# A change to a kernel

A Trainium2 kernel in raw Bass. Each change is traced through the code before it is run; then its result is given, and at the end why.

## The inputs

From the reference program:

~~~python
kernel_name = 'mk_early_fusion_embed_d4_tok_img768_r4_b00562'
~~~

The reference program's inputs, by name, type and shape:

~~~text
x: float32 [16, 3, 84, 84]
x_txt: int32 [16, 77]
L0_tok_conv_w: float32 [192, 3, 16, 16]
L0_tok_conv_b: float32 [192]
L0_tok_pos_table: float32 [1024, 192]
L0_txt_token_embeddings: float32 [50257, 192]
L0_attn_position_embeds: float32 [511, 192]
L0_attn_Wq: float32 [4, 48, 192]
L0_attn_Wk: float32 [4, 48, 192]
L0_attn_bk: float32 [768]
L0_attn_Wv: float32 [4, 48, 48]
L0_attn_bv: float32 [192]
L0_attn_r_kernel: float32 [192, 12, 64]
L0_attn_r_w_bias: float32 [12, 64]
L0_attn_r_r_bias: float32 [12, 64]
L0_attn_Wo: float32 [192, 192]
L0_attn_bo: float32 [192]
L0_attn_gamma: float32 [192]
L0_attn_beta: float32 [192]
L0_ffn_slots: float32 [64, 192]
L0_ffn_scale: float32 [64]
L0_ffn_fc1_weight: float32 [64, 192, 768]
L0_ffn_fc1_bias: float32 [64, 768]
L0_ffn_fc2_weight: float32 [64, 768, 192]
L0_ffn_fc2_bias: float32 [64, 192]
L0_ffn_norm_weight: float32 [192]
L1_attn_ln1_g: float32 [192]
L1_attn_ln1_b: float32 [192]
L1_attn_in_proj_w: float32 [192, 768]
L1_attn_conv_w: float32 [384, 4]
L1_attn_conv_b: float32 [384]
L1_attn_out_proj_w: float32 [384, 192]
L1_attn_ln2_g: float32 [192]
L1_attn_ln2_b: float32 [192]
L1_attn_qkv_w: float32 [192, 576]
L1_attn_qkv_b: float32 [576]
L1_attn_attn_proj_w: float32 [192, 192]
L1_attn_attn_proj_b: float32 [192]
L1_attn_ln3_g: float32 [192]
L1_attn_ln3_b: float32 [192]
L1_attn_ffn1_w: float32 [192, 768]
L1_attn_ffn1_b: float32 [768]
L1_attn_ffn2_w: float32 [768, 192]
L1_attn_ffn2_b: float32 [192]
L1_ffn_router_w: float32 [8, 192]
L1_ffn_w1: float32 [8, 512, 192]
L1_ffn_w2: float32 [8, 192, 512]
L2_attn_w_q: float32 [192, 768]
L2_attn_w_k: float32 [192, 768]
L2_attn_w_v: float32 [192, 768]
L2_attn_w_o: float32 [768, 192]
L2_attn_b_o: float32 [192]
L2_ffn_in_weight: float32 [768, 192]
L2_ffn_in_bias: float32 [768]
L2_ffn_out_weight: float32 [768, 192]
L3_attn_W_qkv: float32 [192, 576]
L3_attn_b_qkv: float32 [576]
L3_ffn_router_w: float32 [8, 192]
L3_ffn_w1: float32 [8, 192, 768]
L3_ffn_b1: float32 [8, 768]
L3_ffn_w2: float32 [8, 768, 192]
L3_ffn_b2: float32 [8, 192]
~~~

## The kernel

This version passes the check below. Parts that the changes do not touch are left out, as marked.

~~~python
from contextlib import ExitStack, contextmanager
import numpy as np
import concourse.bass as bass
from concourse import mybir
F32 = mybir.dt.float32
I32 = mybir.dt.int32
ACT = mybir.ActivationFunctionType
ALU = mybir.AluOpType
AX = mybir.AxisListType
NB = 16
T = 102
NPATCH = 25
# ... lines 13 to 52 left out
SBANKS, TBANKS, OBANKS, XBANKS, FBANKS = (0, 1), (2, 3), (4, 5), (6, 7), (2, 3, 6, 7)
# ... lines 54 to 92 left out
def build(nc, t, out, scratch, flat, notes):
# ... lines 94 to 96 left out
    with ctx:
        def sb(name, shape, dt=F32):
            return ctx.enter_context(nc.sbuf_tensor(name, shape, dt))
# ... lines 100 to 177 left out
        XS = [V[:].rearrange("p (b d) -> p b d", b=NB), SLOTS[0:T, 0:NB * D].rearrange("p (b d) -> p b d", b=NB)]
# ... lines 179 to 187 left out
        ident = sb("ident", [128, 128])
# ... lines 189 to 248 left out
        POS = [a0(T, HEADS, T) for _ in range(2)]
# ... lines 250 to 280 left out
        psum = [ctx.enter_context(nc.psum_tensor(f"bank{k}", [128, 512], F32)) for k in range(8)]
# ... lines 282 to 289 left out
        signal("patches_loaded", "ids_loaded", "words_loaded", "words_behind", "w0_loaded", "w1_loaded", "w2_loaded",
# ... lines 291 to 305 left out
               "bias_loaded", *(f"{w}_{x}{j}" for w in ("fc1", "fc2") for x in ("loaded", "used") for j in range(QRING)),
# ... lines 307 to 321 left out
        PROJBANK = OBANKS[1]
        SCORES, VALUES = (SBANKS + XBANKS[:1], SBANKS), (OBANKS[:1] + XBANKS[1:], OBANKS[:1])
# ... lines 324 to 339 left out
        def _(sp):
# ... lines 341 to 366 left out
            with at.loop(sp, NG) as g:
# ... lines 368 to 384 left out
                for _ in range(2):
# ... lines 386 to 470 left out
        def _(pool):
# ... lines 472 to 478 left out
            step(pool.memset(ident[:], 0.0))
            step(pool.affine_select(out=ident[:], in_=ident[:], compare_op=ALU.not_equal, fill=1.0, base=0,
# ... lines 481 to 500 left out
            def powers(n):
                for _ in range(n):
# ... lines 503 to 544 left out
            pool.tensor_copy(PICK.rearrange("p (s c) -> p s c", s=NSLOT), ident[0:NSLOT, 0:NSLOT].unsqueeze(2).to_broadcast([NSLOT, NSLOT, 32])
# ... lines 546 to 634 left out
        def _(dve):
# ... lines 636 to 642 left out
            def full(k):
                dve.wait_ge(sem[f"bank_full{k}"], at.take(f"bank_full{k}"))
                return psum[k]
# ... lines 646 to 654 left out
            def passed(banks, n=1):
                for _ in range(n):
# ... lines 657 to 699 left out
            def minima(n, pos):
                k = SCORES[pos][n % len(SCORES[pos])]
                dve.wait_ge(sem["scores_ready"], at.take("scores_ready"))
                scores = psum[k][0:T, 0:TU].rearrange("p (h t) -> p h t", h=HPU)
# ... lines 704 to 721 left out
            def attention(dv, pos, finish, between=None):
                for s in range(STEPS + 1):
                    n = s - 6
                    if 0 <= n < UNITS and av_filled(dv, n % UPB):
                        tile, k = 3 * av_place(dv, HPU * (n % UPB))[3], VALUES[pos][fill_of(dv, n) % len(VALUES[pos])]
                        dve.wait_ge(sem["values_ready"], at.take("values_ready"))
                        src = psum[k][:, 0:3 * T].rearrange("p (k t) -> p k t", k=3)
# ... lines 729 to 739 left out
            def values(v, dv, bias):
                per = 2 * D // dv
                v5 = by_head(dv)
                for first in range(0, GB * HEADS, per):
                    k = at.bank(OBANKS)
# ... lines 745 to 753 left out
            def pairs(consume):
                for first in range(0, GB, 2):
                    k = at.bank(OBANKS)
# ... lines 757 to 761 left out
            for k in SBANKS + OBANKS:
# ... lines 763 to 779 left out
            for g in range(NG):
                k = at.bank(OBANKS)
# ... lines 782 to 904 left out
            def slot_scores(g):
                k = at.bank(OBANKS)
# ... lines 907 to 910 left out
            def slot_minima(g):
                k = at.bank(SBANKS)
                dve.wait_ge(sem["scores_ready"], at.take("scores_ready"))
                o = psum[k][0:NSLOT, 0:TG].rearrange("p (b t) -> p b t", b=GB)
# ... lines 915 to 933 left out
            def hidden_columns():
                for half in range(2):
                    k = at.bank(SBANKS)
                    src = full(k)[:, 0:3 * 128].rearrange("p (f c) -> p f c", f=3)
                    free(dve.tensor_copy(HS[:, 3 * half:3 * half + 3, :], src), k)
            def slot_outputs():
                k = at.bank(OBANKS)
                free(dve.tensor_copy(YR, full(k)[:, 0:D]), k)
            def output_columns(q):
                k = at.bank(OBANKS)
# ... lines 944 to 955 left out
            for first in range(0, NB, 2):
                k = at.bank(OBANKS)
# ... lines 958 to 969 left out
            def convolve(g):
                for c in range(CT3):
                    dve.wait_ge(sem["gated"], at.take("gated"))
                    k = at.bank(SBANKS)
# ... lines 974 to 1019 left out
            def logits(g):
                k = at.bank(OBANKS)
# ... lines 1022 to 1054 left out
            def places(between=None):
# ... lines 1056 to 1058 left out
                k = at.bank(OBANKS)
# ... lines 1060 to 1086 left out
                k = at.bank(OBANKS)
                free(dve.tensor_copy(TABLE, full(k)[0:HALVES, 0:TILE // 2]), k)
                k = at.bank(OBANKS)
# ... lines 1090 to 1097 left out
            def experts(biases=None):
# ... lines 1099 to 1101 left out
                def turned_rows(i):
                    k = at.bank(SBANKS)
                    free(dve.tensor_copy(XTG[i % 2], full(k)[:, 0:2 * TILE]), k)
                def outputs(i):
                    k = at.bank(OBANKS)
# ... lines 1107 to 1138 left out
            k = at.bank(OBANKS)
# ... lines 1140 to 1162 left out
            def attend_3(g):
                for first in range(0, GB, 2):
                    k = at.bank(OBANKS)
# ... lines 1166 to 1170 left out
                k = at.bank(SBANKS)
# ... lines 1172 to 1193 left out
        def _(act):
# ... lines 1195 to 1198 left out
            def full(k):
                act.wait_ge(sem[f"bank_full{k}"], at.take(f"bank_full{k}"))
                return psum[k]
# ... lines 1202 to 1206 left out
            def mark(name):
                n = at.bank(MARKS)
                give(activation(amarked[:, n:n + 1], ident[0:1, 0:1], ACT.Copy), name)
            def turned(dst, scale=None, bias=None):
# ... lines 1211 to 1223 left out
            def expert_hidden(n, func, bias=None):
                give(activation(amarked[:, 0:1], ident[0:1, 0:1], func), "gelu_loaded")
# ... lines 1226 to 1246 left out
            def attention(pos=None):
                for s in range(UNITS + 4):
# ... lines 1249 to 1252 left out
                    if s < UNITS:
                        k = SCORES[bool(pos)][s % len(SCORES[bool(pos)])]
                        act.wait_ge(sem["probs_in"], at.take("probs_in"))
                        for j in range(HPU):
                            p = PB[s % 4][:, j, :]
                            last = activation(p, p if pos else psum[k][0:T, cols(j)], ACT.Exp, scale=-1.0,
# ... lines 1259 to 1273 left out
            with at.loop(act, NG) as g:
                turned(XT)
# ... lines 1276 to 1315 left out
            turned(XT)
            for g in range(NG):
                slot_exponentials(CW[g % 2], lambda bb: LG4[g % 2][:, bb, :], g % 2, T)
                if g + 1 < NG:
                    turned(XT)
                k = at.bank(SBANKS)
                slot_exponentials(DP[g % 2], lambda bb: psum[k][0:NSLOT, cols(bb)], 2 + g % 2, NSLOT)
# ... lines 1323 to 1349 left out
            with at.loop(act, NG) as g:
                turned(XT, g1[:, 0, :], b1[:, 0, :])
# ... lines 1352 to 1357 left out
            with at.loop(act, NG) as g:
                turned(XT, g1[:, 1, :], b1[:, 1, :])
# ... lines 1360 to 1372 left out
            with at.loop(act, NG) as g:
                turned(XT, g1[:, 2, :], b1[:, 2, :])
                hidden(FT, ACT.Gelu, lambda m: bf1[:, m:m + 1])
            def router_inputs():
                for g in range(NG):
                    turned(XT)
# ... lines 1379 to 1383 left out
            with at.loop(act, NG) as g:
                turned(XT)
# ... lines 1386 to 1394 left out
            with at.loop(act, NG) as g:
                turned(XT)
                hidden(FT, ACT.Gelu, lambda m: bi2[:, m:m + 1])
            with at.loop(act, NG) as g:
                turned(XT)
# ... lines 1400 to 1407 left out
        def _(pe):
            at = Count("pe", notes)
            def claim(banks, k=None):
                k = at.bank(banks) if k is None else k
                pe.wait_ge(sem[f"bank_free{k}"], at.now(f"bank_full{k}") + 1)
                return k, psum[k]
            def filled(ins, k):
                ins.then_inc(sem[f"bank_full{k}"], at.one(f"bank_full{k}"))
                return k, at.now(f"bank_full{k}")
            def moved(*fillings):
                for k, n in fillings:
                    pe.wait_ge(sem[f"bank_free{k}"], n + 1)
# ... lines 1420 to 1430 left out
            def turn_group(src, part_of):
                out = []
                for part in range(2):
                    k, p = claim(XBANKS)
                    for bb in range(GB):
                        last = pe.transpose(p[0:KD, cols(bb)], part_of(src, bb, part), ident[0:T, 0:T])
                    out.append(filled(last, k))
# ... lines 1438 to 1442 left out
            def xt(x=XN, part_of=halves):
                pe.wait_ge(sem["xn_ready"], at.take("xn_ready"))
                moved(*turn_group(x, part_of))
# ... lines 1446 to 1450 left out
            def pairs(pieces):
                out = []
                for first in range(0, GB, 2):
                    k, p = claim(OBANKS)
                    for bb in (first, first + 1):
                        last = product(p[0:T, (bb - first) * D:(bb - first + 1) * D], pieces(bb))
                    out.append(filled(last, k))
                return out
            def mlp(tiles, w1, x, w2):
                tokens = []
                for m in range(tiles):
                    k, p = claim(FBANKS)
                    last = product(p[:, 0:TG], [(w1[:, part, m * 128:(m + 1) * 128], x(part)) for part in range(2)])
                    tokens.append(filled(last, k))
                for first in range(0, GB, 2):
                    k, p = claim(OBANKS)
                    for bb in (first, first + 1):
                        for m in range(tiles):
                            if bb == 0:
                                moved(tokens[m])
                            last = pe.matmul(p[0:T, (bb - first) * D:(bb - first + 1) * D], HT[:, m, cols(bb)],
                                             w2[:, m, 0:D], start=m == 0, stop=m == tiles - 1)
                    filled(last, k)
            def attention(per_tile, dv, wo, v_moved, pos=None):
# ... lines 1475 to 1480 left out
                for s in range(STEPS):
                    if s < UNITS:
# ... lines 1483 to 1488 left out
                        for j in range(HPU):
                            tile = unit // per_tile * HPU + j
                            last = pe.matmul(psum[k][0:T, cols(j)], QT[:, tile, cols(bb)],
# ... lines 1492 to 1494 left out
                    for bb in range(GB):
                        for i in range(3):
# ... lines 1497 to 1501 left out
                            for m in range(i * parts // 3, (i + 1) * parts // 3):
                                last = pe.matmul(psum[PROJBANK][0:T, 0:D], OT[bb % 2][:, m, :], wo[:, m, :],
                                                 start=m == 0, stop=m == parts - 1)
                            if i == 2:
                                filled(last, PROJBANK)
                    n = s - 5
                    if 0 <= n < UNITS:
# ... lines 1509 to 1511 left out
                        if n == 0:
                            moved(*v_moved)
                        moved(pt_moved[n])
                        if f >= len(places) and (unit == 0 or av_filled(dv, unit - 1)):
                            taken(f - len(places))
                        for j in range(HPU):
                            h = HPU * unit + j
                            row, rows, tile, _ = av_place(dv, h)
                            last = pe.matmul(psum[k][row:row + rows, cols(tile)],
                                             by_head(dv)[:, bb * HEADS + h, :], PT[n % 2][:, j, :],
                                             start=True, stop=True)
                        if av_filled(dv, unit):
                            last.then_inc(sem["values_ready"], 1)
                    n = s - 3
                    if 0 <= n < UNITS:
                        pe.wait_ge(sem["probs_ready"], at.take("probs_ready"))
                        k, p = claim(TBANKS)
                        for j in range(HPU):
                            last = pe.transpose(p[0:T, cols(j)], PB[n % 4][:, j, :], ident[0:T, 0:T])
                        pt_moved[n] = filled(last, k)
                    if pos and s in POS_STEPS:
                        pos(2 + POS_STEPS.index(s) // 3, 2 * (POS_STEPS.index(s) % 3), 2)
                at.one("values_taken", fills(dv) * GB)
                at.one("exp_ready", len(banks))
            pe.wait_ge(sem["patches_loaded"], 64)
            for g in range(NG):
                k, p = claim(OBANKS)
                for n in range(KP // 128):
                    for j in range(GB):
                        last = pe.matmul(p[32 * j:32 * j + NPATCH, 0:D], patchT[:, n, g * GB + j, :], convT[:, n, :],
                                         start=n == 0, stop=n == KP // 128 - 1)
                f = filled(last, k)
            moved(f)
            pe.wait_ge(sem["constants_ready"], 1)
            pe.wait_ge(sem["xn_ready"], at.take("xn_ready"))
            k, p = claim(XBANKS)
            for part in range(2):
                last = pe.transpose(p[0:KD, part * NSLOT:(part + 1) * NSLOT], SL2[:, part * KD:(part + 1) * KD],
                                    ident[0:NSLOT, 0:NSLOT])
            filled(last, k)
            fresh.append(True)
            pe.wait_ge(sem["w0_loaded"], W0_LOADS)
            r_moved = []
            for p6 in range(6):
                k, p = claim(TBANKS)
                r_moved.append(filled(product(p[:, 0:NREL], [(rker[:, part, p6 * 128:(p6 + 1) * 128],
                                                              posT[:, part, :]) for part in range(2)]), k))
            moved(*r_moved[-2:])
            pe.wait_ge(sem["halves_cleared"], at.take("halves_cleared", 2))
            with at.loop(pe, NG) as g:
                xt()
                def project(w, p6):
                    k, p = claim(FBANKS)
                    part, c = p6 // 3, (p6 % 3) * 128
                    return filled(pe.matmul(p[:, 0:TG], w[:, part, c:c + 128], XT[:, part, :],
                                            start=True, stop=True), k)
                def pos(bb, first=0, n=len(POS_PAIRS), banks=XBANKS):
                    for pair in POS_PAIRS[first:first + n]:
                        k, p = claim(banks)
                        for j, h in enumerate(pair):
                            last = pe.matmul(p[0:T, j * NREL:(j + 1) * NREL], head(QR, h, 2, 64, cols(bb)),
                                             head(RT, h, 2, 64, slice(0, NREL)), start=True, stop=True)
                            if j == 0:
                                say_taken(last)
                        filled(last, k)
                q_moved = [project(wq0, p6) for p6 in range(4)]
                moved(*q_moved[0:2])
                pos(0, 0, 2, FBANKS)
                q_moved += [project(wq0, p6) for p6 in (4, 5)]
                moved(*q_moved[2:4])
                pos(0, 2, 2, FBANKS)
                moved(*q_moved[4:6])
                pos(0, 4, 2, FBANKS)
                pos(1, 0, 6, FBANKS)
                k_moved = [project(wk0, p6) for p6 in range(6)]
                v_moved = []
                for first in range(0, GB, 2):
                    k, p = claim(OBANKS)
                    for bb in (first, first + 1):
                        for part in range(2):
                            c = (bb - first) * D + part * KD
                            last = pe.matmul(p[0:T, c:c + KD], XT[:, part, cols(bb)], wv0[:, part, :],
                                             start=True, stop=True)
                    v_moved.append(filled(last, k))
                moved(*k_moved[-2:])
                attention(2, 16, wo0, v_moved, pos)
            def slot_logits(g):
                xt(XND[g])
                k, p = claim(OBANKS)
                for bb in range(GB):
                    last = product(p[0:T, bb * NSLOT:(bb + 1) * NSLOT], token_rows(XT, bb, slT, 0, NSLOT))
# ... lines 1603 to 1608 stand in the diff
                moved(logits)
                k = at.bank(SBANKS)
                pe.wait_ge(sem[f"bank_free{k}"], at.now(f"bank_full{k}") + 1)
# ... lines 1612 to 1631 stand in the diff
                    pe.matmul(p[:, c:c + NSLOT], x[:, bb, 0:128], DW[g % 2][:, bb, :], start=True, stop=True)
                for bb in range(GB):
                    c = GB * NSLOT + bb * NSLOT // 2
                    for odd in range(2):
# ... lines 1636 to 1641 stand in the diff
            def into_slots(q):
                j = q % QRING
                pe.wait_ge(sem[f"fc1_loaded{j}"], 48 * (q // QRING + 1))
                for c0, c1 in ((0, 512), (512, FF)):
                    k, p = claim(TBANKS)
                    o = p[:, 0:c1 - c0]
                    for r in range(RING):
                        s = RING * q + r
                        pe.matmul(o[32 * r:32 * r + 32], YTF[:, NB * s:NB * s + 32],
                                  FULL[j][:, r, c0:c1], start=True, stop=False)
                    for r in range(RING):
                        s, rows = RING * q + r, slice(64 * (r % 2), 64 * (r % 2) + 64)
                        pe.matmul(o[32 * r:32 * r + 32], YTH[rows, NB * (s // 2):NB * (s // 2) + 32],
                                  HALF[j][rows, r // 2, c0:c1], start=False, stop=False)
                    filled(pe.matmul(o, PICK[:, 128 * q:128 * q + 128], BIAS[:, c0:c1], start=False, stop=True), k)
            def out_of_slots(q):
                j = q % QRING
                pe.wait_ge(sem[f"fc2_loaded{j}"], (64 if j == 2 else 16) * (q // QRING + 1))
                moved(*hidden_in[q])
                k, p = claim(OBANKS)
                for f in range(FT):
                    for r in range(RING):
                        last = pe.matmul(p[32 * r:32 * r + 32, 0:D], HS[:, f, 32 * r:32 * r + 32],
                                         SECOND[j][r][:, f * D:(f + 1) * D], start=f == 0, stop=f == FT - 1)
                        if q + 1 < QUADS and f == 0 and r == 0:
                            last.then_inc(sem[f"fc1_used{(q + 1) % QRING}"], 1)
                slot_out[q] = filled(last, k)
            def turn_hidden(q):
                hidden_moved = [(k, at.now(f"bank_full{k}")) for k in TBANKS]
                moved(*hidden_moved)
                hidden_in[q] = []
                for part in range(2):
                    k, p = claim(SBANKS)
                    for f in range(3):
                        last = pe.transpose(p[:, f * 128:(f + 1) * 128],
                                            HR[:, (3 * part + f) * 128:(3 * part + f + 1) * 128], ident[:])
                        if part == 0 and f == 0 and q > 0:
                            last.then_inc(sem[f"fc2_used{(q - 1) % QRING}"], 1)
                        if part == 0 and f == 1 and q == 0:
                            last.then_inc(sem["fc1_used0"], 1)
                    hidden_in[q].append(filled(last, k))
            def turn_outputs(q):
                moved(slot_out[q])
                k, p = claim(OBANKS)
                for part in range(2):
                    last = pe.transpose(p[0:KD, part * 128:(part + 1) * 128], YR[:, part * KD:(part + 1) * KD],
                                        ident[:])
                    if part == 0 and q == QUADS - 1:
                        last.then_inc(sem[f"fc2_used{q % QRING}"], 1)
                return filled(last, k)
            hidden_in, slot_out = {}, {}
            pe.wait_ge(sem["yt_padded"], 3)
            pe.wait_ge(sem["bias_loaded"], 16)
            for q in range(QUADS + 1):
                if q < QUADS:
                    into_slots(q)
                if q > 0:
                    out_of_slots(q - 1)
                if q < QUADS:
                    turn_hidden(q)
                if q > 0:
                    y_moved = turn_outputs(q - 1)
            pe.wait_ge(sem[f"bank_free{y_moved[0]}"], at.now(f"bank_full{y_moved[0]}") + 1)
            y2 = {}
            for s in range(NB + 1):
                if s < NB:
                    k, p = claim(XBANKS)
                    for part in range(2):
                        last = pe.transpose(p[0:NSLOT, part * KD:(part + 1) * KD], Y2T[:, part, :, s],
                                            ident[0:KD, 0:KD])
                    y2[s] = filled(last, k)
                if s >= 1:
                    b = s - 1
                    moved(y2[b])
                    if b % 2 == 0:
                        k, p = claim(OBANKS)
                        kk = k
                    last = pe.matmul(psum[kk][0:T, (b % 2) * D:(b % 2 + 1) * D], CT[:, b, :], Y2[b % 2],
                                     start=True, stop=True)
                    if b % 2:
                        filled(last, kk)
            pe.wait_ge(sem["w1_loaded"], 16 * W1_LOADS)
            pe.wait_ge(sem["padded"], 1)
            def zeros_there(n):
                pe.wait_ge(sem["halves_cleared"], at.take("halves_cleared", n))
            def convolution_in():
                at.first_banks()
                xt()
                for c in range(CT3):
                    k, p = claim(SBANKS)
                    filled(product(p[:, 0:TG], two(win1, c * 128, (c + 1) * 128)), k)
                    k, p = claim(TBANKS)
                    filled(product(p[:, 0:TG], two(win1, INNER + c * 128, INNER + (c + 1) * 128)), k)
# ... lines 1735 to 1740 stand in the diff
                    convolution_in()
                    convolution_out(place)
            convolution_in()
            convolution_out(0)
            convolution_out(1)
            zeros_there(1)
            with at.loop(pe, NG) as g:
                xt()
                qk = []
                for dst in range(6):
                    k, p = claim(XBANKS)
                    qk.append(filled(product(p[:, 0:TG], two(wqk1, dst * 128, (dst + 1) * 128)), k))
                v_moved = pairs(lambda bb: token_rows(XT, bb, wqkv1, 2 * D, 3 * D))
                moved(*qk[-2:])
                attention(4, 16, wp1, v_moved)
            with at.loop(pe, NG) as g:
                xt()
                mlp(FT, wf1, lambda part: XT[:, part, :], wf2)
            def stay_busy(n):
                for _ in range(n):
                    pe.matmul(psum[SBANKS[0]][:, 0:128], ident[:], ident[:], start=True, stop=True)
            def router_inputs(w, layer):
                for g in range(NG):
                    pe.wait_ge(sem["xn_ready"], at.take("xn_ready"))
                    turned = turn_group(XS[layer][:, g * GB:(g + 1) * GB, :], in_twos)
                    stay_busy(3)
                    moved(*turned)
                    fresh.append(True)
                    k, p = claim(OBANKS)
                    for bb in range(GB):
                        last = product(p[0:T, bb * NE:(bb + 1) * NE], token_rows(XT, bb, w, 0, NE))
                    filled(last, k)
                    stay_busy(5)
            def ranks():
                stay_busy(18)
                pe.wait_ge(sem["mask_ready"], at.take("mask_ready"))
                k, p = claim(OBANKS)
                pe.matmul(p[0:T, 0:NE], ones[0:T, 0:T], COUNT, start=True, stop=True)
                filled(pe.matmul(p[0:T, NE:2 * NE], BEFORE, COUNT, start=True, stop=True), k)
                stay_busy(24)
            def tables():
                k, p = claim(OBANKS)
                for j in range(PICKS):
                    if j % 8 == 0:
                        pe.wait_ge(sem["names_ready"], at.take("names_ready"))
                        pe.wait_ge(sem["onehot_ready"], at.take("onehot_ready"))
                    last = pe.matmul(p[0:HALVES, 0:TILE // 2], NAMED[:, j, :], ONEHOT[:, j, :],
                                     start=j == 0, stop=j == PICKS - 1)
                moved(filled(last, k))
                k, p = claim(OBANKS)
                for h in range(2):
                    last = pe.matmul(p[64 * h:64 * h + 64, 0:TILES], TABLE,
                                     ident[0:HALVES, h * TILES:(h + 1) * TILES], start=True, stop=True)
                filled(last, k)
                stay_busy(14)
            def experts(n, layer):
                per, w2 = n // 128 // 2, second_weights(n // 128)
                turns, hidden, used = {}, {}, []
                pe.wait_ge(sem["second_loaded"], 16 * (layer + 1))
                pe.wait_ge(sem["experts_known"], at.take("experts_known"))
                def say_used(ins):
                    if used:
                        ins.then_inc(sem[f"expert_used{used.pop()}"], 1)
                def turn(i):
                    r = i % XRING
                    pe.wait_ge(sem[f"gathered{r}"], at.take(f"gathered{r}", 16))
                    k, p = claim(SBANKS)
                    say_used(pe.transpose(p[:, 0:TILE], XG[r][:, 0:TILE], ident[:]))
                    turns[i] = filled(pe.transpose(p[:, TILE:2 * TILE], XG[r][:, TILE:2 * TILE], ident[:]), k)
                def first(i):
                    r = i % WRING
                    pe.wait_ge(sem[f"expert_in{r}"], at.take(f"expert_in{r}", 48))
                    moved(turns[i])
                    x = XTG[i % 2]
                    banks = [claim(FBANKS) for _ in range(2)]
                    w_all, w_half = first_weights(r, n)
                    for m in range(per):
                        c = slice(m * 128, (m + 1) * 128)
                        for j, (k, p) in enumerate(banks):
                            pe.matmul(p[:, c], w_all[:, (j * per + m) * 128:(j * per + m + 1) * 128], x[:, 0:TILE],
# ... lines 1821 to 1825 left out
                    hidden[i] = [filled(last, k) for last, (k, p) in zip(both, banks)]
                    used.append(r)
                def second(i):
                    e = pe.value_load(EXPERTS[0:1, i:i + 1], min_val=0, max_val=NE - 1)
                    moved(*hidden[i])
                    k, p = claim(OBANKS)
# ... lines 1832 to 1835 left out
                    filled(last, k)
# ... lines 1837 to 1847 left out
            k, p = claim(OBANKS)
            filled(pe.matmul(p[0:T, 0:NB * NE], ones[0:T, 0:T], E1[0].rearrange("p b e -> p (b e)"),
# ... lines 1850 to 1855 left out
            with at.loop(pe, NG) as g:
                xt()
                qk = []
                for w in (wq2, wk2):
                    for p6 in range(6):
                        k, p = claim(XBANKS)
                        qk.append(filled(product(p[:, 0:TG], two(w, p6 * 128, (p6 + 1) * 128)), k))
                v_moved = []
                for bb in range(GB):
                    for c in range(0, FF, 2 * D):
                        k, p = claim(OBANKS)
                        v_moved.append(filled(product(p[0:T, 0:2 * D], token_rows(XT, bb, wv2, c, c + 2 * D)), k))
                moved(*qk[-2:])
# ... lines 1869 to 1872 left out
            with at.loop(pe, NG) as g:
                xt()
                qk = []
                for dst in range(4):
                    k, p = claim(XBANKS)
                    qk.append(filled(product(p[0:KD, 0:TG], two(wqkv3, dst * KD, (dst + 1) * KD)), k))
                v_moved = pairs(lambda bb: token_rows(XT, bb, wqkv3, 2 * D, 3 * D))
                moved(*qk[-2:])
                k, p = claim(SBANKS)
# ... lines 1882 to 1884 left out
                moved(*v_moved, filled(last, k))
# ... lines 1886 to 1965 left out
~~~

## The check

Each version is built for the chip and then run in the instruction-level simulator with its race detector on. The run must end, and the outputs must be finite and agree with the reference within bounds. A version can fail by a data race, a semaphore race, a deadlock, NaN or inf, wrong values, a read of memory that it has not written, or a refusal by the build. The simulator fills memory that was never written with NaN and refuses most reads of bytes that still belong to an earlier tile. The race detector takes semaphore waits and drains, with what follows from them, as order. Queue order serves between TensorE's matmuls and transposes, except in the row-tile case below; on another engine it does not order a compute instruction's write after an earlier compute instruction's read, whatever the distance. It also counts as data races, when nothing orders them, two engines on one PSUM bank and 32-partition quadrant, reads included; two matmuls from different row tiles of one tiling mode into one bank and quadrant; and two Pool instructions in which different Q7 cores both read or both write the same 16 partitions, the cores being counted from each operand's start partition. A wait on an engine's compute instruction covers its earlier compute instructions. Most reads of SBUF or PSUM bytes last written under another tensor's name are refused, padding included.

## Change 1, to the kernel above

~~~diff
--- before.py
+++ after.py
@@ -1603,6 +1603,10 @@
                 return filled(last, k)
             at.first_banks()
             at.one("exp_ready", 2 * NG)
+            def keep_clock(n, k=SBANKS[1]):
+                for _ in range(n):
+                    pe.matmul(psum[k][:, 0:128], ident[:], ident[:], start=True, stop=True)
+            keep_clock(16)
             logits = slot_logits(0)
             for g in range(NG):
                 x = XND[g]
@@ -1612,20 +1616,25 @@
                 for bb in range(GB):
                     last = pe.transpose(psum[k][0:NSLOT, cols(bb)], LG4[g % 2][:, bb, :], ident[0:T, 0:T])
                 last.then_inc(sem["scores_ready"], at.one("scores_ready"))
+                keep_clock(3, SBANKS[(g + 1) % 2])
                 if g + 1 < NG:
                     logits = slot_logits(g + 1)
+                keep_clock(3, SBANKS[(g + 1) % 2])
                 pe.wait_ge(sem["combine_in"], at.take("combine_in"))
                 k, p = claim(TBANKS)
                 pe.sem_inc(sem["tensor_passed"], 1)
                 for bb in range(GB):
                     last = pe.transpose(p[0:NSLOT, cols(bb)], CW[g % 2][:, bb, :], ident[0:T, 0:T])
                 filled(last, k)
+                keep_clock(3, SBANKS[(g + 1) % 2])
                 pe.wait_ge(sem["dispatch_in"], at.take("dispatch_in"))
                 k, p = claim(TBANKS)
                 pe.sem_inc(sem["tensor_passed"], 1)
                 for bb in range(GB):
                     last = pe.transpose(p[0:T, bb * NSLOT:(bb + 1) * NSLOT], DP[g % 2][:, bb, :], ident[0:NSLOT, 0:NSLOT])
-                moved(filled(last, k))
+                turned = filled(last, k)
+                keep_clock(3, SBANKS[(g + 1) % 2])
+                moved(turned)
                 k, p = claim(XBANKS)
                 for bb in range(GB):
                     c = bb * NSLOT
@@ -1636,6 +1645,7 @@
                         last = pe.matmul(p[64 * odd:64 * odd + 64, c:c + NSLOT // 2], x[:, bb, 128:D],
                                          DW[g % 2][:, bb, odd:NSLOT:2], start=True, stop=True)
                 y_moved = filled(last, k)
+                keep_clock(3, SBANKS[(g + 1) % 2])
             at.first_banks()
             last_bank = y_moved[0]
             pe.wait_ge(sem[f"bank_free{last_bank}"], at.now(f"bank_full{last_bank}") + 1)
@@ -1735,6 +1745,7 @@
             def convolution_out(place):
                 pe.wait_ge(sem["gated"], at.take("gated", CT3) + CT3)
                 pairs(lambda bb: token_rows(QT[:, CT3 * place:CT3 * place + CT3, :], bb, wout1))
+            keep_clock(14)
             convolution_in()
             with at.loop(pe, (NG - 2) // 2):
                 for place in range(2):
~~~

### Trace

1. The diff, hunk by hunk.
 - Hunk 1 defines `keep_clock(n, k=SBANKS[1])`: n matmuls of `ident` by `ident` into `psum[k][:, 0:128]`, `start=True, stop=True`, with no semaphore. It calls `keep_clock(16)` on bank 1 before `slot_logits(0)`.
 - Hunk 2 adds four `keep_clock(3, SBANKS[(g + 1) % 2])` calls inside the slot loop: after `scores_ready`, after `slot_logits(g + 1)`, after the CW transposes and after the DP transposes. The last splits `moved(filled(last, k))` into `turned = filled(last, k)` and `moved(turned)`.
 - Hunk 3 adds a fifth such call after `y_moved = filled(last, k)`.
 - Hunk 4 adds `keep_clock(14)` on bank 1 before `convolution_in()`.

2. Operand legality. `ident` is `sb("ident", [128, 128])`, F32 in SBUF, and serves as stationary and moving operand. The output is 128 partitions by 128 fp32, 512 bytes of a 2 KiB bank. Pool writes `ident`, and PE passed `pe.wait_ge(sem["constants_ready"], 1)` long before. The whole tensor is memset, so partitions 102 to 127 are written too. `stay_busy` issues the same instruction form later in the file.

3. Which bank does each group really use? `at.first_banks()` stands just before the new helper, and in the loop `k = at.bank(SBANKS)` draws once per g. `slot_logits` draws from XBANKS and OBANKS, and CW and DP from TBANKS. The body of `Count` is left out. The names and the two-bank tuple give bank 0 at g=0, 1 at g=1, 0 at g=2, 1 at g=3, that is g % 2. The filler then goes to 1, 0, 1, 0. `keep_clock` never calls `at.bank`, so the rotation and all counts stay level with DVE and ACT.

4. g=0, filler in bank 1. Can an old reader of bank 1 still be running, either here or at `keep_clock(16)`? The last users are the scores of the first attention, in SBANKS. PE transposes PB only after `pe.wait_ge(sem["probs_ready"], at.take("probs_ready"))` for each n up to UNITS-1, and the value products come two steps later. With positions, ACT exponentiates `p`, the PB slice, so DVE must have consumed the PSUM scores before `probs_in`. The chain is DVE read, `probs_in`, ACT, then DVE and Pool in turn, `probs_ready`, PE. Bank 1 has no reader left on either engine.

5. Trip g=1. PE waits `bank_free1`, then writes the transposes into bank 1 and signals `scores_ready`. Filler goes to bank 0, which DVE's `slot_minima(0)` and ACT's `slot_exponentials(DP[0], ... psum[k][0:NSLOT, cols(bb)] ...)` read in trip 0. No new wait for `bank_free0` is placed here. Does anything order those reads first? In trip 0 PE executed `pe.wait_ge(sem["dispatch_in"], at.take("dispatch_in"))` and then transposed `DP[0][:, bb, :]` for every bb. DP holds the exponentials of all bb read from bank 0, so the dispatch signal must come after the last exponential. The minima feed those exponentials, so the DVE reads come earlier still. The producer of `dispatch_in` is left out, but the unchanged DP transposes need the same order.

6. Filler inside trip 1 while DVE and ACT read bank 1: it writes bank 0, another bank. The Trainium skill on PSUM says that two engines collide on the same bank and quadrant, while different banks run clean. All five calls use the same expression, so none moves onto the bank being read.

7. End of a trip into the next. At g=0 the last filler writes bank 1, and g=1 transposes into bank 1. Both are PE instructions, and the Trainium skill's TensorE page has MATMULs start and complete in program order. Is there a row tile issue? Filler contracts over 128 rows and the transpose of LG4 over T=102, both from row 0, so both use the full row tile. Could the filler's values survive to a reader? The transposes overwrite exactly the columns that are read, with transposition setting fresh data.

8. Middle and last trips. g=2: real bank 0, filler bank 1, whose readers of g=1 ended before `dispatch_in` of trip 1. g=3 (NG=4 if GB=4): real bank 1, filler bank 0, covered by `dispatch_in` of trip 2. The fifth call at g=3 writes bank 0, which has no outstanding reader. The next SBANKS user is `turn_hidden(0)`, by `claim(SBANKS)`, again on PE, with `filled` signalling only after its own transposes.

9. Accumulation groups. Does a filler's `start=True` clear bits of an open group? It clears the has_written bits of a whole bank. The banks holding groups at that time are OBANKS for logits, TBANKS for transposes and XBANKS for y, never 0 or 1. The g-th transposes are complete writes, and in the other bank anyway.

10. Signals. `last.then_inc(sem["scores_ready"], ...)` is attached before the first filler, and `filled(last, k)` precedes each later one. The filler does not rebind the outer `last`, `k` or `p`, since its `k` is a parameter. `turned` is a pair of bank and count, and `moved(*fillings)` unpacks `for k, n in fillings`: one pair is passed, as before. `router_inputs` has its own local `turned`. No wait is added or lost, so no cycle can arise.

11. `keep_clock(14)`, bank 1. Previous readers are DVE's `hidden_columns`, copying both SBANKS fills of each q. For the last q, `out_of_slots(QUADS - 1)` runs `moved(*hidden_in[q])`, waiting for both banks' frees. After that only OBANKS and XBANKS are claimed, for `turn_outputs`, Y2T and the CT products. The following `convolution_in` claims SBANKS on PE; each `product` there rewrites the columns read. The helper is in scope, being defined at the level of the PE function.

12. Weighing. The filler touches no semaphore and no data that is read later. The riskiest access is the first filler of trips 1 to 3, which writes the bank of the previous trip without a `bank_free` wait. `pe.wait_ge(sem["dispatch_in"], at.take("dispatch_in"))` of the previous trip closes it, since DP depends on every read of that bank. The remaining doubt lies in the unprinted rotation of `at.bank` and the unprinted producer of `dispatch_in`. The forecast is a pass.

Verdict before the run: it passes the check (chance of passing: 90 in 100).

### Result

The version passed the check. It also gave the right result on a Trainium2 chip.

## Why change 1 passed

A near version failed with a data race:

~~~text
PsumBankConflict: PSUM bank conflict (core 0): DVE READ(bank4) and the earlier PE WRITE(bank4) both use PSUM bank 4, partitions 0-31, and nothing orders them: the earlier instruction is PE instruction #1165 and engine DVE is only synchronized with PE instructions through #1148.
Prior Instruction I-11872 :  PE Matmult out=[dt.float32@bank4_set+384:[[512, 128], [1, 128]]] in=[dt.float32@ident_set:[[128, 128], [1, 128]], dt.float32@ident_set:[[128, 128], [1, 128]]] start_tensor_calc=True stop_tensor_calc=True tile_size=(128, 128) tile_position=(0, 0) 
[cut]
~~~

From that version to this one:

~~~diff
--- before.py
+++ after.py
@@ -1604,7 +1604,7 @@
             at.first_banks()
             at.one("exp_ready", 2 * NG)
-            def keep_clock(n):
+            def keep_clock(n, k=SBANKS[1]):
                 for _ in range(n):
-                    pe.matmul(psum[OBANKS[0]][:, 384:512], ident[:], ident[:], start=True, stop=True)
+                    pe.matmul(psum[k][:, 0:128], ident[:], ident[:], start=True, stop=True)
             keep_clock(16)
             logits = slot_logits(0)
@@ -1617,8 +1617,8 @@
                     last = pe.transpose(psum[k][0:NSLOT, cols(bb)], LG4[g % 2][:, bb, :], ident[0:T, 0:T])
                 last.then_inc(sem["scores_ready"], at.one("scores_ready"))
-                keep_clock(3)
+                keep_clock(3, SBANKS[(g + 1) % 2])
                 if g + 1 < NG:
                     logits = slot_logits(g + 1)
-                keep_clock(3)
+                keep_clock(3, SBANKS[(g + 1) % 2])
                 pe.wait_ge(sem["combine_in"], at.take("combine_in"))
                 k, p = claim(TBANKS)
@@ -1627,5 +1627,5 @@
                     last = pe.transpose(p[0:NSLOT, cols(bb)], CW[g % 2][:, bb, :], ident[0:T, 0:T])
                 filled(last, k)
-                keep_clock(3)
+                keep_clock(3, SBANKS[(g + 1) % 2])
                 pe.wait_ge(sem["dispatch_in"], at.take("dispatch_in"))
                 k, p = claim(TBANKS)
@@ -1634,5 +1634,5 @@
                     last = pe.transpose(p[0:T, bb * NSLOT:(bb + 1) * NSLOT], DP[g % 2][:, bb, :], ident[0:NSLOT, 0:NSLOT])
                 turned = filled(last, k)
-                keep_clock(3)
+                keep_clock(3, SBANKS[(g + 1) % 2])
                 moved(turned)
                 k, p = claim(XBANKS)
@@ -1646,5 +1646,5 @@
                                          DW[g % 2][:, bb, odd:NSLOT:2], start=True, stop=True)
                 y_moved = filled(last, k)
-                keep_clock(3)
+                keep_clock(3, SBANKS[(g + 1) % 2])
             at.first_banks()
             last_bank = y_moved[0]
~~~

The easiest break is the first filler of a trip with g ≥ 1. It writes `SBANKS[(g + 1) % 2]`, the bank that DVE and ACT read in the trip before, and no `bank_free` wait stands in front of it. The previous trip's `pe.wait_ge(sem["dispatch_in"], at.take("dispatch_in"))` closes this. PE transposes `DP` after that wait, and `DP` holds ACT's exponentials of every column read from that bank, shifted by DVE's minima. The current scores lie in the other bank, so the filler stays off the bank being read.

The near version sent every filler to `psum[OBANKS[0]][:, 384:512]`. Its message names a PE matmul of `ident` by `ident` into `bank4_set+384` and a DVE read of bank 4, with DVE synchronized only through PE #1148 while the filler is #1165. Bank 4 also takes fills that DVE evacuates, likely the slot logits. A filler issued after such a fill has no wait for DVE's read. The separate columns do not help, since the checker counts by bank and 32-partition quadrant, as does the Trainium skill's PSUM page. The part of the message that is shown does not name the DVE instruction or say which filler call it was. The new bank choice removes exactly this pairing.

The trace in hindsight. The forecast was right. Step 5 decided it, with steps 3 and 6: the alternating bank, and `dispatch_in` standing behind every read of the previous one. Steps 3, 5 and 12 rest on left-out lines: the body of `Count` and the producer of `dispatch_in`. Step 4 also leans on the unprinted producer of `probs_in`. The simulator result settles for this build that no such pair was unordered; the right result on a Trainium2 chip is a separate fact and agrees with it.

To carry over. When filler matmuls without semaphores are added to keep TensorE busy, check for each call which PSUM bank other engines may still read and which earlier PE wait covers those reads. Unused columns of a bank that another engine is reading give no protection.
